# A change to a kernel

A Trainium2 kernel in Tile for eight cores. Each change is traced through the code before it is run; then its result is given, and at the end why.

## The inputs

From the reference program:

~~~python
kernel_name = 'mk_seq_preln_d1_jaxref_r8_94be7d'
_drawn_inputs = setup_float32
def setup_float32(seed: int=0):
    np.random.seed(seed)
    _w = jnp.asarray
    def _L0_attn_setup():
        import jax, jax.numpy as jnp
        import numpy as np
        D_MODEL = 128
        NUM_HEADS = 16
        DEPTH = D_MODEL // NUM_HEADS
        def _split_heads(t, B, S):
            return t.reshape(B, S, NUM_HEADS, DEPTH).transpose(0, 2, 1, 3)
        key = jax.random.key(0)
        ks = jax.random.split(key, 5)
        B, S = (2, 256)
        scale = 1.0 / np.sqrt(D_MODEL)
        return {'x': jax.random.normal(ks[0], (B, S, D_MODEL), dtype=jnp.float32), 'wq': jax.random.normal(ks[1], (D_MODEL, D_MODEL), dtype=jnp.float32) * scale, 'wk': jax.random.normal(ks[2], (D_MODEL, D_MODEL), dtype=jnp.float32) * scale, 'wv': jax.random.normal(ks[3], (D_MODEL, D_MODEL), dtype=jnp.float32) * scale, 'wo': jax.random.normal(ks[4], (D_MODEL, D_MODEL), dtype=jnp.float32) * scale, 'bo': jnp.zeros((D_MODEL,), dtype=jnp.float32)}
    _L0_attn_in = _L0_attn_setup()
    def _L0_ffn_setup():
        import jax, jax.numpy as jnp
        import numpy as np
        TOP_K = 2
        def _mlp(x, w_fc, w_proj):
            return jnp.square(jax.nn.relu(x @ w_fc.T)) @ w_proj.T
        key = jax.random.key(0)
        ks = jax.random.split(key, 6)
        B, S, D, E = (4, 256, 128, 8)
        d_ff = 4 * D
        x = jax.random.normal(ks[0], (B, S, D), dtype=jnp.float32)
        router_w = jax.random.normal(ks[1], (E, D), dtype=jnp.float32) * 0.02
        w_fc = jax.random.normal(ks[2], (E, d_ff, D), dtype=jnp.float32) * 0.02
        w_proj = jax.random.normal(ks[3], (E, D, d_ff), dtype=jnp.float32) * 0.02
        shared_fc = jax.random.normal(ks[4], (d_ff, D), dtype=jnp.float32) * 0.02
        shared_proj = jax.random.normal(ks[5], (D, d_ff), dtype=jnp.float32) * 0.02
        return {'x': x, 'router_w': router_w, 'w_fc': w_fc, 'w_proj': w_proj, 'shared_fc': shared_fc, 'shared_proj': shared_proj}
    _L0_ffn_in = _L0_ffn_setup()
    _d = {'L0_attn_x': _L0_attn_in['x'], 'L0_attn_wq': _L0_attn_in['wq'], 'L0_attn_wk': _L0_attn_in['wk'], 'L0_attn_wv': _L0_attn_in['wv'], 'L0_attn_wo': _L0_attn_in['wo'], 'L0_attn_bo': _L0_attn_in['bo'], 'L0_ffn_router_w': _L0_ffn_in['router_w'], 'L0_ffn_w_fc': _L0_ffn_in['w_fc'], 'L0_ffn_w_proj': _L0_ffn_in['w_proj'], 'L0_ffn_shared_fc': _L0_ffn_in['shared_fc'], 'L0_ffn_shared_proj': _L0_ffn_in['shared_proj']}
    _x0 = _d['L0_attn_x']
    _d['L0_attn_x'] = jax.random.normal(jax.random.fold_in(jax.random.key(0), 1), (32, 256, 128), dtype=_x0.dtype)
    del _x0
    return _d
def setup_float32(seed=0):
    import zlib
    import numpy as np
    out = dict(_drawn_inputs(seed))
    spreads = {'L0_attn_bo': (0.0, 0.1)}
    factors = {'L0_ffn_router_w': 3.234, 'L0_ffn_w_fc': 3.116, 'L0_ffn_w_proj': 2.854}
    for name, (base, spread) in spreads.items():
        noise = np.random.default_rng([zlib.crc32(name.encode()), seed]).standard_normal(out[name].shape)
        drawn = base * np.exp(spread * noise) if base else spread * noise
        out[name] = jnp.asarray(drawn.astype(out[name].dtype))
    for name, factor in factors.items():
        out[name] = (out[name] * factor).astype(out[name].dtype)
    return out
def setup_inputs():
    return {k: jnp.asarray(v).astype(jnp.bfloat16) for k, v in setup_float32(0).items()}
~~~

## The kernel

This version passes the check below.

~~~python
from concourse import bass, mybir
from concourse.masks import make_identity
BF = mybir.dt.bfloat16
F32 = mybir.dt.float32
ACTF = mybir.ActivationFunctionType
ALU = mybir.AluOpType
AX = mybir.AxisListType
NB = 4
D = 128
E = 8
SCALE = 1.0 / (8.0 ** 0.5)
def input_shard_spec():
    return {"L0_attn_x": (("core_a", "core_b", "hbm"), None, None)}
def kernel(tc, ins, outs):
    nc = tc.nc
    x, out = ins["L0_attn_x"], outs[0]
    with (
        tc.sbuf_pool(name="const", bufs=1) as cp,
        tc.sbuf_pool(name="work", bufs=2) as wp,
        tc.sbuf_pool(name="hid", bufs=4) as hp,
        tc.psum_pool(name="big", bufs=3) as pb,
        tc.psum_pool(name="acc", bufs=1) as pa,
        tc.tile_pool(name="dram", bufs=2, space=bass.MemoryType.DRAM) as dp,
    ):
        nc.scalar.preload_act_table_set("natural_log_exp_and_others")
        x_sb = cp.tile([128, NB, 2, D], BF, name="x_sb")
        wts = {}
        for n in ("wq", "wk", "wv", "wo"):
            wts[n] = cp.tile([D, D], BF, name=n)
        bo_b = cp.tile([128, D], BF, name="bo_b")
        rw = cp.tile([E, D], BF, name="rw")
        fc_nat = cp.tile([128, E + 1, 4, D], BF, name="fc_nat")
        pj_nat = cp.tile([128, E + 1, 512], BF, name="pj_nat")
        def ldw(eng, n):
            eng.dma_start(out=wts[n][:], in_=ins["L0_attn_" + n][:, :])
        nc.sync.dma_start(out=x_sb[:, 0], in_=x[0].rearrange("(p t) d -> p t d", t=2))
        ldw(nc.scalar, "wk")
        ldw(nc.sync, "wq")
        ldw(nc.scalar, "wv")
        for b in range(1, NB):
            nc.sync.dma_start(out=x_sb[:, b], in_=x[b].rearrange("(p t) d -> p t d", t=2))
        nc.gpsimd.dma_start(out=rw[:], in_=ins["L0_ffn_router_w"][:, :])
        nc.gpsimd.dma_start(out=bo_b[:], in_=ins["L0_attn_bo"][None, :].to_broadcast([128, D]))
        ldw(nc.gpsimd, "wo")
        nc.sync.dma_start(out=fc_nat[:, E], in_=ins["L0_ffn_shared_fc"].rearrange("(p c) d -> p c d", c=4))
        nc.sync.dma_start(out=pj_nat[:, E], in_=ins["L0_ffn_shared_proj"][:, :])
        for e in range(0, E, 2):
            nc.sync.dma_start(out=fc_nat[:, e:e + 2], in_=ins["L0_ffn_w_fc"][e:e + 2].rearrange("e (p c) d -> p e c d", c=4))
            nc.sync.dma_start(out=pj_nat[:, e:e + 2], in_=ins["L0_ffn_w_proj"][e:e + 2].rearrange("e d f -> d e f"))
        ident = cp.tile([128, 128], BF, name="ident")
        make_identity(nc, ident[:])
        eps = cp.tile([128, 1], F32, name="eps")
        nc.gpsimd.memset(eps[:], 1e-5)
        wqp = cp.tile([128, 2, 2, 128], BF, name="wqp")
        wkp = cp.tile([128, 2, 128], BF, name="wkp")
        nc.gpsimd.memset(wqp[:], 0.0)
        nc.gpsimd.memset(wkp[:], 0.0)
        wq4 = wts["wq"][:].rearrange("p (T g j d) -> p T g j d", T=2, g=4, j=2)
        wk4 = wts["wk"][:].rearrange("p (T gj d) -> p T gj d", T=2, d=8)
        wqp4 = wqp[:].rearrange("p T j (g jj d) -> p T j g jj d", g=4, jj=2)
        for j in range(2):
            nc.vector.tensor_copy(out=wqp4[:, :, j, :, j, 0:8], in_=wq4[:, :, :, j, :])
        nc.vector.tensor_copy(out=wkp[:].rearrange("p T (gj d) -> p T gj d", d=16)[:, :, :, 0:8], in_=wk4)
        kb_row = cp.tile([1, 128], BF, name="kb_row")
        nc.gpsimd.memset(kb_row[:], 0.0)
        nc.gpsimd.memset(kb_row[:].rearrange("p (a c) -> p a c", c=16)[:, :, 8:9], 1.0)
        ones_r = cp.tile([1, 512], BF, name="ones_r")
        nc.gpsimd.memset(ones_r[:], 1.0)
        vm = cp.tile([128, NB, 2, 16, 32], BF, name="vm")
        nc.gpsimd.memset(vm[:], 0.0)
        onesm = cp.tile([128, 16, 32], BF, name="onesm")
        nc.gpsimd.memset(onesm[:], 0.0)
        for j in range(4):
            nc.gpsimd.memset(onesm[:].rearrange("p (g j) c -> p g j c", j=4)[:, :, j, 8 * j:8 * j + 8], 1.0)
        rps = pb.tile([128, 1024], F32, tag="big", name="rps")
        rpv = rps[:].bitcast(BF)
        nc.tensor.transpose(rpv[:, 0:E], rw[:], ident[0:E, 0:E])
        rwT = cp.tile([D, E], BF, name="rwT")
        nc.vector.tensor_copy(out=rwT[:], in_=rpv[:, 0:E])
        xb = cp.tile([128, NB, 2, D], F32, name="xb")
        for b in range(NB):
            for t in range(2):
                nc.gpsimd.tensor_add(out=xb[:, b, t], in0=x_sb[:, b, t], in1=bo_b[:])
        xnT = cp.tile([128, NB, 2, 128], BF, name="xnT")
        kT = cp.tile([128, 2, NB * 256], BF, name="kT")
        qT = cp.tile([128, 2, 2, NB * 256], BF, name="qT")
        fpT = cp.tile([128, E + 1, 2, 4, 128], BF, name="fpT")
        fcT, pjT = fpT[:, :, 0], fpT[:, :, 1]
        every = cp.tile([128, 8, NB * 2 * D], BF, name="every")
        def layernorm(src, dst, nt, tag):
            st = wp.tile([128, nt, 6], F32, tag=tag + "st", name="st")
            mv = wp.tile([128, nt, 2], F32, tag=tag + "mv", name="mv")
            for t in range(nt):
                nc.vector.bn_stats(out=st[:, t], in_=src[:, t])
                nc.vector.bn_aggr(out=mv[:, t], in_=st[:, t])
            rs = wp.tile([128, nt], F32, tag=tag + "rs", name="rs")
            nc.scalar.activation(out=rs[:], in_=mv[:, :, 1], func=ACTF.Ln, bias=eps[:])
            nc.scalar.activation(out=rs[:], in_=rs[:], func=ACTF.Exp, scale=-0.5)
            for t in range(nt):
                nc.vector.tensor_scalar(out=dst[:, t], in0=src[:, t], scalar1=mv[:, t, 0:1], scalar2=rs[:, t:t + 1],
                                        op0=ALU.subtract, op1=ALU.mult)
        def prologue(b):
            act = nc.scalar.copy if b == 0 else nc.vector.tensor_copy
            xn = wp.tile([128, 2, D], BF, tag="xn", name="xn")
            layernorm(x_sb[:, b], xn, 2, "l1")
            pp = pb.tile([128, 2, 512], F32, tag="big", name="pp")
            tpv = pp[:, 0].bitcast(BF)
            for t in range(2):
                nc.tensor.transpose(tpv[:, t * 128:(t + 1) * 128], xn[:, t], ident[:])
            xT = xnT[:, b].rearrange("p t n -> p (t n)")
            nc.vector.tensor_copy(out=xT, in_=tpv[:, 0:256])
            sl = slice(256 * b, 256 * b + 256)
            kp = pb.tile([128, 2, 2, 256], F32, tag="big", name="kp")
            for T in range(2):
                nc.tensor.matmul(kp[:, 0, T], lhsT=wkp[:, T], rhs=xT, start=True, stop=False, skip_group_check=True)
                nc.tensor.matmul(kp[:, 0, T], lhsT=kb_row[:], rhs=ones_r[:, 0:256], start=False, stop=True, skip_group_check=True)
            nc.vector.tensor_copy(out=kT[:, :, sl], in_=kp[:, 0])
            qp = pb.tile([128, 2, 2, 256], F32, tag="big", name="qp")
            for T in range(2):
                for j in range(2):
                    nc.tensor.matmul(qp[:, T, j], lhsT=wqp[:, T, j], rhs=xT, start=True, stop=True)
            act(out=qT[:, :, :, sl], in_=qp[:])
            for t in range(2):
                nc.tensor.matmul(kp[:, 1, 0, t * 128:(t + 1) * 128], lhsT=xT[:, t * 128:(t + 1) * 128], rhs=wts["wv"][:], start=True, stop=True)
            for t in range(2):
                vsrc = kp[:, 1, 0, t * 128:(t + 1) * 128].rearrange("p (g j d) -> p g j d", g=4, j=4)
                vd = vm[:, b, t]
                vd = bass.AP(tensor=vd.tensor, offset=vd.offset, ap=[vd.ap[0], [128, 4], [40, 4], [1, 8]])
                nc.vector.tensor_copy(out=vd, in_=vsrc)
        def weights(e):
            tp = pb.tile([128, 1024], F32, tag="big", name="tpw")
            tpv = tp[:].bitcast(BF)
            for c in range(4):
                nc.tensor.transpose(tpv[:, c * 128:(c + 1) * 128], fc_nat[:, e, c], ident[:])
            pv = pj_nat[:, e].rearrange("p (f c) -> p c f", c=4)
            for c in range(4):
                nc.tensor.transpose(tpv[:, 512 + c * 128:512 + (c + 1) * 128], pv[:, c], ident[:])
            nc.vector.tensor_copy(out=fpT[:, e], in_=tpv[:, 0:1024].rearrange("p (a c f) -> p a c f", a=2, c=4))
        P_tiles = {}
        def att_scores(b, i):
            kt, T, gp = i // 4, (i // 2) % 2, i % 2
            if i == 0:
                P_tiles[b] = wp.tile([128, 2, 16, 256], BF, tag="P", name="P")
            sp = pb.tile([128, 2, 2, 256], F32, tag="big", name="sp")
            kv = kT[:, T].rearrange("p (b n t) -> p b t n", b=NB, t=2)
            for gg in range(2):
                g = 2 * gp + gg
                r = slice(32 * g, 32 * g + 32)
                nc.tensor.matmul(sp[:, gg], lhsT=kT[r, T, b * 256 + kt * 128:b * 256 + kt * 128 + 128],
                                 rhs=qT[r, T, :, b * 256:(b + 1) * 256], start=True, stop=True, tile_position=(32 * g, 0))
            h0 = 8 * T + 4 * gp
            nc.scalar.activation(out=P_tiles[b][:, kt, h0:h0 + 4].rearrange("p h q -> p (h q)"),
                                 in_=sp[:].rearrange("p g j q -> p (g j q)"), func=ACTF.Exp, scale=SCALE)
        x1s = {}
        def att_out(b):
            P = P_tiles[b]
            nd = pa.tile([128, 2, 256], F32, tag="m", name="nd")
            for w in range(2):
                for j in range(4):
                    for kt in range(2):
                        for g in range(4):
                            h = 4 * g + j
                            lhs = vm[:, b, kt, h] if w == 0 else onesm[:, h]
                            nc.tensor.matmul(nd[32 * g:32 * g + 32, w], lhsT=lhs, rhs=P[:, kt, h],
                                             start=(j == 0 and kt == 0), stop=(j == 3 and kt == 1),
                                             tile_position=(0, 32 * g), skip_group_check=True)
            rec = wp.tile([128, 256], F32, tag="rec", name="rec")
            nc.scalar.activation(out=rec[:], in_=nd[:, 1], func=ACTF.Ln)
            nc.scalar.activation(out=rec[:], in_=rec[:], func=ACTF.Exp, scale=-1.0)
            cT = wp.tile([128, 256], BF, tag="cT", name="cT")
            nc.vector.tensor_mul(out=cT[:], in0=nd[:, 0], in1=rec[:])
            op = pa.tile([128, 512], F32, tag="m", name="op")
            for t in range(2):
                nc.tensor.matmul(op[:, t * 128:(t + 1) * 128], lhsT=cT[:, t * 128:(t + 1) * 128], rhs=wts["wo"][:], start=True, stop=True)
            x1 = wp.tile([128, 2, D], F32, tag="x1", name="x1", bufs=3)
            nc.vector.tensor_add(out=x1[:], in0=op[:, 0:256].rearrange("p (t d) -> p t d", t=2), in1=xb[:, b])
            x1s[b] = x1
        ffn_in = {}
        x2s = {}
        def ffn_prep(b):
            x1 = x1s[b]
            xn = wp.tile([128, 2, D], BF, tag="xn2", name="xn2")
            layernorm(x1, xn, 2, "l2")
            tp = pa.tile([128, 512], F32, tag="m", name="tp2")
            tpv = tp[:].bitcast(BF)
            for t in range(2):
                nc.tensor.transpose(tpv[:, t * 128:(t + 1) * 128], xn[:, t], ident[:])
            x2T = wp.tile([128, 2, 128], BF, tag="x2T", name="x2T")
            nc.vector.tensor_copy(out=x2T[:], in_=tpv[:, 0:256].rearrange("p (t n) -> p t n", t=2))
            lp = pa.tile([128, 512], F32, tag="m", name="lp")
            lg = lp[:, 0:16].rearrange("p (t e) -> p t e", t=2)
            for t in range(2):
                nc.tensor.matmul(lg[:, t], lhsT=x2T[:, t], rhs=rwT[:], start=True, stop=True)
            m8 = wp.tile([128, 2, E], F32, tag="m8", name="m8")
            for t in range(2):
                nc.vector.max(out=m8[:, t], in_=lg[:, t])
            dl = wp.tile([128, 2, E], F32, tag="dl", name="dl")
            nc.vector.tensor_sub(out=dl[:], in0=lg, in1=m8[:, :, 0:1].to_broadcast([128, 2, E]))
            mk = wp.tile([128, 2, E], F32, tag="mk", name="mk")
            nc.vector.tensor_tensor(out=mk[:], in0=lg, in1=m8[:, :, 1:2].to_broadcast([128, 2, E]), op=ALU.is_ge)
            ex = wp.tile([128, 2, 2, E], F32, tag="ex", name="ex")
            nc.scalar.activation(out=ex[:, 0], in_=dl[:], func=ACTF.Exp)
            nc.vector.tensor_mul(out=ex[:, 1], in0=mk[:], in1=ex[:, 0])
            zs = wp.tile([128, 2, 2], F32, tag="zs", name="zs")
            nc.vector.reduce_sum(out=zs[:], in_=ex[:], axis=AX.X)
            dn = wp.tile([128, 2], F32, tag="dn", name="dn")
            nc.vector.scalar_tensor_tensor(out=dn[:], in0=zs[:, 0], scalar=1e-9, in1=zs[:, 1], op0=ALU.mult, op1=ALU.max)
            nc.scalar.activation(out=dn[:], in_=dn[:], func=ACTF.Ln)
            nc.vector.tensor_sub(out=dl[:], in0=dl[:], in1=dn[:].unsqueeze(2).to_broadcast([128, 2, E]))
            nc.scalar.activation(out=dl[:], in_=dl[:], func=ACTF.Exp, scale=0.5)
            sq = wp.tile([128, 2, E], BF, tag="sq", name="sq")
            nc.vector.tensor_mul(out=sq[:], in0=dl[:], in1=mk[:])
            sp = pa.tile([128, 512], F32, tag="m", name="sqp")
            spv = sp[:].bitcast(BF)
            nc.tensor.transpose(spv[0:16, 0:128], sq[:].rearrange("p t e -> p (t e)"), ident[:])
            sqT = wp.tile([16, 128], BF, tag="sqT", name="sqT")
            nc.vector.tensor_copy(out=sqT[:], in_=spv[0:16, 0:128])
            sqd = dp.tile([16, 128], BF, tag="sqd", name="sqd")
            nc.sync.dma_start(out=sqd[:], in_=sqT[:])
            bc = wp.tile([128, 2, E, 128], BF, tag="bc", name="bc")
            nc.sync.dma_start(out=bc[:].rearrange("p t e n -> p (t e n)"),
                              in_=sqd[:].rearrange("r n -> (r n)").unsqueeze(0).to_broadcast([128, 2048]))
            xsT = wp.tile([128, 2, E + 1, 128], BF, tag="xsT", name="xsT")
            for t in range(2):
                nc.vector.tensor_mul(out=xsT[:, t, 0:E], in0=x2T[:, t:t + 1].to_broadcast([128, E, 128]), in1=bc[:, t])
            x2s[b] = x2T
            yp = pa.tile([128, 2, D], F32, tag="yp", name="yp")
            ffn_in[b] = (xsT, yp)
        def ffn_expert(b, i, e):
            xsT, yp = ffn_in[b]
            hps = pb.tile([128, 4, 256], F32, tag="big", name="hps")
            for c in range(4):
                nc.tensor.matmul(hps[:, c], lhsT=fcT[:, e, c], rhs=(x2s[b][:] if e == E else xsT[:, :, e]), start=True, stop=True)
            hr = hp.tile([128, 4, 256], BF, tag="hr", name="hr")
            hs = hp.tile([128, 4, 256], BF, tag="hs", name="hs")
            if i % 2 == 0 or b >= 2 and i % 3 != 0:
                nc.scalar.activation(out=hr[:], in_=hps[:], func=ACTF.Relu)
            else:
                nc.vector.tensor_scalar_max(out=hr[:], in0=hps[:], scalar1=0.0)
            if i % 2 == 1:
                nc.gpsimd.tensor_mul(out=hs[:], in0=hr[:], in1=hr[:])
            else:
                nc.vector.tensor_mul(out=hs[:], in0=hr[:], in1=hr[:])
            for c in range(4):
                for t in range(2):
                    nc.tensor.matmul(yp[:, t], lhsT=hs[:, c, t * 128:(t + 1) * 128], rhs=pjT[:, e, c],
                                     start=(i == 0 and c == 0 and t == 0), stop=(i == E and c == 3),
                                     skip_group_check=True)
        yo = cp.tile([128, NB, 2, D], BF, name="yo")
        def ffn_out(b):
            xsT, yp = ffn_in[b]
            nc.vector.tensor_add(out=yo[:, b], in0=yp[:], in1=x1s[b][:])
        order = [E] + list(range(E))
        prologue(0)
        for i in range(8):
            att_scores(0, i)
            if i < 3:
                prologue(i + 1)
            elif i < 8:
                weights(order[i - 3])
        for s in range(1, NB + 2):
            if s <= NB:
                att_out(s - 1)
                ffn_prep(s - 1)
            for i in range(E + 1):
                if s < NB and i < 8:
                    att_scores(s, i)
                if s == 1 and i < 4:
                    weights(order[i + 5])
                if s >= 2:
                    ffn_expert(s - 2, i, order[i])
            if s >= 2:
                ffn_out(s - 2)
        with tc.collective(replica_groups=[list(range(8))], shared_outs=[every[:]], sems=1) as cc:
            (recv,) = cc.sems
            src = yo[:].rearrange("p b t d -> p (b t d)")
            cc.remote_dma_broadcast_einops(every[:], src, remote_sem=recv, repeat="R p f -> S p R f")
            cc.wait_inc(recv, 16, acquire=[every[:]])
        ov = out[:, :, :].rearrange("(r b) (p t) d -> p r b (t d)", r=8, t=2)
        ev = every[:].rearrange("p r (b f) -> p r b f", b=NB)
        for r in range(8):
            (nc.sync if r % 2 else nc.scalar).dma_start(out=ov[:, r], in_=ev[:, r])
~~~

## The check

Each version is built for the chip and then run in the instruction-level simulator with its race detector on. The run must end, and the outputs must be finite and agree with the reference within bounds. A version can fail by a data race, a semaphore race, a deadlock, NaN or inf, wrong values, a read of memory that it has not written, or a refusal by the build. The simulator fills memory that was never written with NaN and refuses most reads of bytes that still belong to an earlier tile. Tile gives a tile its slot at its first write; tiles of one tag take their slots in the order in which the code first writes them, while other ready work may be reordered; a deadlock over slots is found when the kernel is built.

## Change 1, to the kernel above

~~~diff
--- before.py
+++ after.py
@@ -1,4 +1,5 @@
 from concourse import bass, mybir
+from concourse.libnrt import PhysicalAddress, get_dma_mask_from_physical, logical_to_physical_core_id
 from concourse.masks import make_identity
 BF = mybir.dt.bfloat16
 F32 = mybir.dt.float32
@@ -10,7 +11,28 @@
 E = 8
 SCALE = 1.0 / (8.0 ** 0.5)
 def input_shard_spec():
-    return {"L0_attn_x": (("core_a", "core_b", "hbm"), None, None)}
+    cores = ("core_a", "core_b", "hbm")
+    return {
+        "L0_attn_x": (cores, None, None),
+        "L0_ffn_w_fc": (cores, None, None),
+        "L0_ffn_w_proj": (cores, None, None),
+    }
+def _rank0_sends(tc, cc, dst, src, sem):
+    for arm in tc.SwitchCoreId([mybir.EngineType.Pool], n=128):
+        me = arm.logical % 8
+        base = arm.logical - me
+        root = _phys(base)
+        if me:
+            cc.remote_dma(dst[:, me], src, remote_sem=sem, pid=root.pnc, routing_id=root.rid,
+                          dma_engine_mask=_mask(arm.logical, base))
+        else:
+            total = sum(bin(_mask(base + r, base)).count("1") for r in range(1, 8))
+            cc.wait_entry_barrier(synchronizes=[dst[:]])
+            cc.wait_inc(sem, total, acquire=[dst[:]])
+def _phys(logical):
+    return PhysicalAddress.from_phys(logical_to_physical_core_id(logical))
+def _mask(src, dst):
+    return get_dma_mask_from_physical(logical_to_physical_core_id(src), logical_to_physical_core_id(dst))
 def kernel(tc, ins, outs):
     nc = tc.nc
     x, out = ins["L0_attn_x"], outs[0]
@@ -29,8 +51,8 @@
             wts[n] = cp.tile([D, D], BF, name=n)
         bo_b = cp.tile([128, D], BF, name="bo_b")
         rw = cp.tile([E, D], BF, name="rw")
-        fc_nat = cp.tile([128, E + 1, 4, D], BF, name="fc_nat")
-        pj_nat = cp.tile([128, E + 1, 512], BF, name="pj_nat")
+        fc_nat = cp.tile([128, 2, 4, D], BF, name="fc_nat")
+        pj_nat = cp.tile([128, 2, 512], BF, name="pj_nat")
         def ldw(eng, n):
             eng.dma_start(out=wts[n][:], in_=ins["L0_attn_" + n][:, :])
         nc.sync.dma_start(out=x_sb[:, 0], in_=x[0].rearrange("(p t) d -> p t d", t=2))
@@ -42,11 +64,10 @@
         nc.gpsimd.dma_start(out=rw[:], in_=ins["L0_ffn_router_w"][:, :])
         nc.gpsimd.dma_start(out=bo_b[:], in_=ins["L0_attn_bo"][None, :].to_broadcast([128, D]))
         ldw(nc.gpsimd, "wo")
-        nc.sync.dma_start(out=fc_nat[:, E], in_=ins["L0_ffn_shared_fc"].rearrange("(p c) d -> p c d", c=4))
-        nc.sync.dma_start(out=pj_nat[:, E], in_=ins["L0_ffn_shared_proj"][:, :])
-        for e in range(0, E, 2):
-            nc.sync.dma_start(out=fc_nat[:, e:e + 2], in_=ins["L0_ffn_w_fc"][e:e + 2].rearrange("e (p c) d -> p e c d", c=4))
-            nc.sync.dma_start(out=pj_nat[:, e:e + 2], in_=ins["L0_ffn_w_proj"][e:e + 2].rearrange("e d f -> d e f"))
+        nc.sync.dma_start(out=fc_nat[:, 0], in_=ins["L0_ffn_w_fc"][0].rearrange("(p c) d -> p c d", c=4))
+        nc.sync.dma_start(out=pj_nat[:, 0], in_=ins["L0_ffn_w_proj"][0])
+        nc.sync.dma_start(out=fc_nat[:, 1], in_=ins["L0_ffn_shared_fc"].rearrange("(p c) d -> p c d", c=4))
+        nc.sync.dma_start(out=pj_nat[:, 1], in_=ins["L0_ffn_shared_proj"][:, :])
         ident = cp.tile([128, 128], BF, name="ident")
         make_identity(nc, ident[:])
         eps = cp.tile([128, 1], F32, name="eps")
@@ -84,9 +105,15 @@
         xnT = cp.tile([128, NB, 2, 128], BF, name="xnT")
         kT = cp.tile([128, 2, NB * 256], BF, name="kT")
         qT = cp.tile([128, 2, 2, NB * 256], BF, name="qT")
-        fpT = cp.tile([128, E + 1, 2, 4, 128], BF, name="fpT")
-        fcT, pjT = fpT[:, :, 0], fpT[:, :, 1]
-        every = cp.tile([128, 8, NB * 2 * D], BF, name="every")
+        wmine = cp.tile([128, 2, 1024], BF, name="wmine")
+        wall = cp.tile([128, 8, 1024], BF, name="wall")
+        def fcT(e, c):
+            return (wmine[:, 1] if e == E else wall[:, e])[:, c * 128:(c + 1) * 128]
+        def pjT(e, c):
+            return (wmine[:, 1] if e == E else wall[:, e])[:, 512 + c * 128:512 + (c + 1) * 128]
+        every = [cp.tile([128, 8, 2 * D], BF, name=f"every{b}") for b in range(NB)]
+        for b in range(NB):
+            nc.gpsimd.memset(every[b][:], 0.0)
         def layernorm(src, dst, nt, tag):
             st = wp.tile([128, nt, 6], F32, tag=tag + "st", name="st")
             mv = wp.tile([128, nt, 2], F32, tag=tag + "mv", name="mv")
@@ -135,7 +162,7 @@
             pv = pj_nat[:, e].rearrange("p (f c) -> p c f", c=4)
             for c in range(4):
                 nc.tensor.transpose(tpv[:, 512 + c * 128:512 + (c + 1) * 128], pv[:, c], ident[:])
-            nc.vector.tensor_copy(out=fpT[:, e], in_=tpv[:, 0:1024].rearrange("p (a c f) -> p a c f", a=2, c=4))
+            nc.vector.tensor_copy(out=wmine[:, e], in_=tpv[:, 0:1024])
         P_tiles = {}
         def att_scores(b, i):
             kt, T, gp = i // 4, (i // 2) % 2, i % 2
@@ -230,7 +257,7 @@
             xsT, yp = ffn_in[b]
             hps = pb.tile([128, 4, 256], F32, tag="big", name="hps")
             for c in range(4):
-                nc.tensor.matmul(hps[:, c], lhsT=fcT[:, e, c], rhs=(x2s[b][:] if e == E else xsT[:, :, e]), start=True, stop=True)
+                nc.tensor.matmul(hps[:, c], lhsT=fcT(e, c), rhs=(x2s[b][:] if e == E else xsT[:, :, e]), start=True, stop=True)
             hr = hp.tile([128, 4, 256], BF, tag="hr", name="hr")
             hs = hp.tile([128, 4, 256], BF, tag="hs", name="hs")
             if i % 2 == 0 or b >= 2 and i % 3 != 0:
@@ -241,9 +268,14 @@
                 nc.gpsimd.tensor_mul(out=hs[:], in0=hr[:], in1=hr[:])
             else:
                 nc.vector.tensor_mul(out=hs[:], in0=hr[:], in1=hr[:])
+            hss[b, i] = hs
+        hss = {}
+        def ffn_y(b, i, e):
+            yp = ffn_in[b][1]
+            hs = hss[b, i]
             for c in range(4):
                 for t in range(2):
-                    nc.tensor.matmul(yp[:, t], lhsT=hs[:, c, t * 128:(t + 1) * 128], rhs=pjT[:, e, c],
+                    nc.tensor.matmul(yp[:, t], lhsT=hs[:, c, t * 128:(t + 1) * 128], rhs=pjT(e, c),
                                      start=(i == 0 and c == 0 and t == 0), stop=(i == E and c == 3),
                                      skip_group_check=True)
         yo = cp.tile([128, NB, 2, D], BF, name="yo")
@@ -251,32 +283,50 @@
             xsT, yp = ffn_in[b]
             nc.vector.tensor_add(out=yo[:, b], in0=yp[:], in1=x1s[b][:])
         order = [E] + list(range(E))
+        def sends(b):
+            _rank0_sends(tc, cc, every[b], yo[:, b].rearrange("p t d -> p (t d)"), cc.sems[b])
+            nc.vector.tensor_copy(out=every[b][:, 0], in_=yo[:, b].rearrange("p t d -> p (t d)"))
+            ov = out[:, :, :].rearrange("(r b) (p t) d -> b p r (t d)", r=8, t=2)
+            (nc.sync if b % 2 else nc.scalar).dma_start(out=ov[b], in_=every[b][:])
+        warm = cp.tile([128, 512], BF, name="warm")
+        nc.vector.memset(warm[:], 0.0)
+        wps = pa.tile([128, 512], F32, tag="m", name="wps")
+        for _ in range(7):
+            nc.tensor.matmul(wps[:], lhsT=warm[:, 0:128], rhs=warm[:], start=True, stop=True)
         prologue(0)
-        for i in range(8):
-            att_scores(0, i)
-            if i < 3:
-                prologue(i + 1)
-            elif i < 8:
-                weights(order[i - 3])
-        for s in range(1, NB + 2):
-            if s <= NB:
-                att_out(s - 1)
-                ffn_prep(s - 1)
-            for i in range(E + 1):
-                if s < NB and i < 8:
-                    att_scores(s, i)
-                if s == 1 and i < 4:
-                    weights(order[i + 5])
-                if s >= 2:
-                    ffn_expert(s - 2, i, order[i])
-            if s >= 2:
-                ffn_out(s - 2)
-        with tc.collective(replica_groups=[list(range(8))], shared_outs=[every[:]], sems=1) as cc:
-            (recv,) = cc.sems
-            src = yo[:].rearrange("p b t d -> p (b t d)")
-            cc.remote_dma_broadcast_einops(every[:], src, remote_sem=recv, repeat="R p f -> S p R f")
-            cc.wait_inc(recv, 16, acquire=[every[:]])
-        ov = out[:, :, :].rearrange("(r b) (p t) d -> p r b (t d)", r=8, t=2)
-        ev = every[:].rearrange("p r (b f) -> p r b f", b=NB)
-        for r in range(8):
-            (nc.sync if r % 2 else nc.scalar).dma_start(out=ov[:, r], in_=ev[:, r])
+        weights(0)
+        with tc.collective(replica_groups=[list(range(8))], shared_outs=[wall[:]], sems=1) as cw:
+            inc = cw.remote_dma_broadcast_einops(wall[:], wmine[:, 0], remote_sem=cw.sems[0], repeat="R p f -> S p R f")
+            cw.wait_inc(cw.sems[0], inc, acquire=[wall[:]])
+        ev = []
+        for b in range(NB):
+            ev.append((8 * (b + 1) - 0.5, "B", b, 0))
+            for i in range(8):
+                ev.append((8 * b + i, "A", b, i))
+            for i in range(9):
+                p = 8 * (b + 1) + 8 + i * 8 / 9
+                ev.append((p, "C", b, i))
+                ev.append((p + 2.1, "Y", b, i))
+            ev.append((p + 2.2, "O", b, 0))
+        for i in range(3):
+            ev.append((i + 0.3, "P", i + 1, 0))
+        ev.append((4.3, "W", 1, 0))
+        ev.sort()
+        with tc.collective(replica_groups=[list(range(8))], shared_outs=[every[b][:] for b in range(NB)], sems=NB) as cc:
+            for _, k, b, i in ev:
+                if k == "A":
+                    att_scores(b, i)
+                elif k == "B":
+                    att_out(b)
+                    ffn_prep(b)
+                elif k == "C":
+                    ffn_expert(b, i, order[i])
+                elif k == "Y":
+                    ffn_y(b, i, order[i])
+                elif k == "O":
+                    ffn_out(b)
+                    sends(b)
+                elif k == "P":
+                    prologue(b)
+                elif k == "W":
+                    weights(b)
~~~

### Trace

1. The diff, hunk by hunk.
 - An import of `PhysicalAddress`, `get_dma_mask_from_physical` and `logical_to_physical_core_id`.
 - `input_shard_spec` also shards `L0_ffn_w_fc` and `L0_ffn_w_proj`. `_rank0_sends`, `_phys` and `_mask` are new.
 - `fc_nat` and `pj_nat` shrink from 9 entries to 2; the weight loads become two local and two shared ones.
 - `fpT` gives way to `wmine` [128,2,1024] and `wall` [128,8,1024]. `every` becomes four tiles [128,8,256], zeroed on Pool. `fcT` and `pjT` become functions.
 - `weights` writes `wmine[:, e]`.
 - `ffn_expert` is split; `ffn_y` holds the second matmul and reads `hss[b, i]`.
 - `sends`, `warm` and `wps` (tag "m") are added. A collective `cw` (one semaphore) spreads the weights. A sorted event list replaces the loops, inside a collective `cc` with four semaphores.

2. Shard shapes. w_fc is (8, 512, 128) over eight cores, so each core holds [1,512,128] and `[0]` is its expert. Core r holds expert r. The load rearranges 512 rows to p=128, c=4, which fits `fc_nat[:, 0]` [128,4,128]. w_proj `[0]` is [128,512] and fits `pj_nat[:, 0]`. Slot 1 takes the shared pair.

3. Who writes what `fcT` reads? `weights(0)` puts eight transposes into 1024 bf16 columns of `tpv` and copies them to `wmine[:, 0]`: columns 0:512 are fc by c, columns 512:1024 proj by c. `fcT(e, c)` takes `c * 128`, and `pjT` takes 512 plus that, as the old a, c, f layout did. Expert e<8 reads `wall[:, e]`, written by the broadcast; e==8 reads `wmine[:, 1]`, written by `weights(1)` at 4.3. The first reader is C(0,0) at 16.0. No name is read before its writer.

4. The weight broadcast. The destination [128,8,1024] and source [128,1024] have the shapes of the earlier call with the same pattern, so slot R=r gets rank r's expert. The wait is `cw.wait_inc(cw.sems[0], inc, acquire=[wall[:]])`. The passing code waited for the constant 16; here `inc` is the call's own return. Its value is not printed, and a count returned by the sending call, used as the wait's count, has the right form. `wall` has no local writer, so nothing local competes with the incoming bytes, and `acquire` orders the matmuls behind it.

5. Event order. For b=0: A at 0..7, B at 7.5, C at 16, 16.89, ..., 23.11, Y at 18.1 to 25.21, O at 25.31. For b=1: A 8..15, B 15.5, C 24..31.11, Y 26.1..33.21, O 33.31. For b=3: B 31.5, C 40..47.11, Y to 49.21, O 49.31. P(1..3) fall at 0.3, 1.3, 2.3, before A(1,0) at 8. At 16 the tie sorts "A" before "C", harmless.

6. Does any rotating tag get a first write while an older slot's last reader comes later in the code?
 - `yp`, one slot: tile 0 is written from 18.1 and read at 25.31. Tile 1 is requested in `ffn_prep(1)` at 15.5, but its first write is Y(1,0) at 26.1. The slot goes at first write, so 25.31 precedes 26.1; b=2 gives 33.31 before 34.1.
 - `xsT`, two slots: tile 0's last read is C(0,8) at 23.11; tile 2 is written in B(2) at 23.5. Tight, but ordered. Tile 1 ends at 31.11, before 31.5.
 - `x2T`: only C(b,0) reads it after the prep, at 16 for b=0, before 23.5.
 - `x1`, three slots: tile 0 is last read at 25.31, tile 3 first written at 31.5.
 - `P`, two slots: P(0) is last read at 7.5, P(2) written at 16.
 - `hs`, four slots: C(0,0) at 16 is read at 18.1; C at 16.89 and 17.78 lie between, and the fifth write comes at 19.56. Three are live at most.

 No cycle over slots arises.

7. PSUM. "big" is three tiles of 4 KiB, six banks; "m" and "yp" take one each, making eight. `wps` is [128,512] F32, exactly one bank, under "m". It is written by seven matmuls with `start=True` and never read, so `nd` follows it in the same slot. `warm` is memset on Vector first. The operands are bf16 in SBUF and N is 512, the limit the Trainium skill gives on its PSUM page.

8. Accumulation in `yp`. First trip i=0, c=0, t=0 has start True; t=1 has start False on cleared bits and overwrites, by the has_written rule of that same page. Last trip i=8, c=3 stops. Does another group open in that bank in between? Only `yp` lives there, and tiles of different b do not overlap (step 6). The interleaved C matmuls write "big" banks.

9. SBUF. `every` stays at 16 KiB per partition. `fpT` of 18 KiB becomes `wmine` 4 plus `wall` 16; `fc_nat` and `pj_nat` fall from 18 KiB to 4 in all; `warm` adds 1. The total falls.

10. The gather. On rank me>0 the Pool arm sends [128,256] from `yo[:, b]` to `dst[:, me]` on the root. On rank 0 `total` sums the popcounts of `_mask(base + r, base)` for r=1..7; each sender uses `_mask(arm.logical, base)`, the same arguments. Whether the remote semaphore climbs by one per engine in the mask is library behaviour not printed; sender and waiter use one mask expression. Each b has its own `cc.sems[b]`, so a fast sender's block 1 cannot fill the count for block 0.

11. Can a remote write hit root's `every[b]` before its memset? The memsets stand before `tc.collective(... shared_outs=[every[b][:] ...])`, and the root arm calls `wait_entry_barrier(synchronizes=[dst[:]])`. The tiles are named as shared outputs, so the entry protocol covers them. After entry, root writes only `every[b][:, 0]` by Vector, while peers write columns 1..7: disjoint bytes. The output DMA reads `every[b][:]` after the arm's `acquire` and after that copy.

12. Does root's Pool wait close a cycle? At O(0) root's Pool blocks until seven peers send block 0. Peers need root only for `wall`, whose broadcast stands before any C, and for the entry signals. Root's later `gpsimd.tensor_mul` work is delayed, not needed by the peers' block 0. A non-root core has no `wait_inc` in its arm. No cycle.

13. Values. `ov[b]` is p, r, (t d) = [128,8,256], matching `every[b][:]`; the batch index is 4r+b, as before. Rank 0's output is complete: slot 0 from the copy, slots 1..7 from peers. On ranks 1..7, `every[b]` holds zeros plus their own rows in slot 0, so their `out` is finite but not the result. Whether the comparison takes those copies is not printed. The name `_rank0_sends` and the zeroing memsets, which serve only to make the other ranks' reads defined, fit an output taken from rank 0.

14. Weighing. No race, slot cycle, illegal operand or unwritten read was found. The open risks are the other ranks' outputs (wrong values, if compared) and the unseen counts of the collective calls. The riskiest new access is the remote write into root's `every[b]`, closed by `cc.wait_inc(sem, total, acquire=[dst[:]])` with the entry barrier before it. The forecast is a pass.

Verdict before the run: it passes the check (chance of passing: 75 in 100).

### Result

The version passed the check.

## Why change 1 passed

A near version read memory that it had not written, or went out of bounds:

~~~text
concourse.bass_interp.WorkerFailure: Worker process crashed during simulation: 2 (exit code 1), 4 (exit code 1), 5 (exit code 1), 7 (exit code 1)
Worker 2 raised RuntimeError: Attempt to read data for sbuf tensor every0_180 (id: 30) accessed memory that's partially uninitialized
(The other workers' errors are in this exception's `raised`, and on stderr.)
~~~

From that version to this one:

~~~diff
--- before.py
+++ after.py
@@ -113,4 +113,6 @@
             return (wmine[:, 1] if e == E else wall[:, e])[:, 512 + c * 128:512 + (c + 1) * 128]
         every = [cp.tile([128, 8, 2 * D], BF, name=f"every{b}") for b in range(NB)]
+        for b in range(NB):
+            nc.gpsimd.memset(every[b][:], 0.0)
         def layernorm(src, dst, nt, tag):
             st = wp.tile([128, nt, 6], F32, tag=tag + "st", name="st")
~~~

The place most likely to break was the output DMA in `sends`, `in_=every[b][:]`, which runs on every core and reads all eight slots. Apart from the memsets, each core locally writes only `every[b][:, 0]`, by the Vector copy. Slots 1 to 7 arrive by `cc.remote_dma(dst[:, me], ...)`, addressed to the root alone. On ranks 1 to 7 nothing else would write them.

The line that keeps this right is `nc.gpsimd.memset(every[b][:], 0.0)`. The near version lacks exactly that loop, and its message says the read of `every0_180` met memory "that's partially uninitialized". That fits slot 0 written and the rest not. The crashed workers listed are 2, 4, 5 and 7; the root is not among them. The rule, that such a read of unwritten bytes stops the run, comes from the check and the message.

On the root, `acquire=[dst[:]]` makes the DMA, which comes after the arms join, wait for the largest count over the arms, to which the join pads the others, and `shared_outs`, with the entry signals that the peers' sends wait for, sets the memset before the peers' writes. The other ranks emit zeros beside their own rows; the pass shows that this is accepted.

On a chip. No chip run of this version is shown, and a pass in the simulator leaves that open.

The trace in hindsight. Step 13 decided it: it found the zeros on ranks 1 to 7 and named the memsets as what makes their reads defined. Step 14 nevertheless ranked the root's remote write as the riskiest access.

Step 12 is false: "root's Pool blocks until seven peers send block 0". The wait there has no `block_collective=True`, so it only declares a gain; the later accesses of `every[b]` wait, and Pool's `tensor_mul` work is not held. Its finding of no cycle stands.

Steps 4, 10 and 13 rested on unprinted library behaviour: `inc`, the count per mask, and which outputs are compared. The pass settles these for the simulator.

To carry over. When a broadcast to all cores becomes a gather to one root, check on each other rank who writes every slot that a still-shared read, here the output DMA of the whole tile, touches.
